# A change to a kernel

A Trainium2 kernel in raw Bass. Each change is traced through the code before it is run; then its result is given, and at the end why.

## The inputs

The reference program's inputs, by name, type and shape:

~~~text
x: float32 [2, 1024, 256]
cond_1024: float32 [2, 256]
L0_cond_Wx: float32 [256, 1024]
L0_cond_Wh: float32 [256, 1024]
L0_cond_b: float32 [1024]
L0_ffn_Wqkv: float32 [6, 256, 3072]
L0_ffn_q_scale: float32 [6, 64]
L0_ffn_k_scale: float32 [6, 64]
L0_ffn_Wo: float32 [6, 1024, 256]
L0_ffn_ln_g: float32 [6, 256]
L0_ffn_ln_b: float32 [6, 256]
L0_ffn_W1: float32 [6, 256, 1364]
L0_ffn_b1: float32 [6, 1364]
L0_ffn_W2: float32 [6, 682, 256]
L0_ffn_b2: float32 [6, 256]
~~~

## The kernel

This version passes the check below. Parts that the changes do not touch are left out, as marked.

~~~python
from contextlib import ExitStack
import concourse.bass as bass
from concourse import mybir
F32 = mybir.dt.float32
BF16 = mybir.dt.bfloat16
ALU = mybir.AluOpType
ACT = mybir.ActivationFunctionType
AX_X = mybir.AxisListType.X
P = 128
BATCH, SEQ, DIM = 2, 1024, 256
KT = DIM // P
DEPTH, HEADS, DHEAD, WINDOW = 6, 16, 64, 64
INNER = HEADS * DHEAD
# ... lines 14 to 20 left out
GATES = 4 * DIM
GM = GATES // P
QK_SCALE = 8.0
LN_EPS = 1e-5
NORM_FLOOR = 1e-24
# ... lines 26 to 30 left out
HC = KT * BATCH
XWC = GM * PARTS * BATCH
XW32 = GM * BATCH
SLOTS = 11
LAST_SLOTS = (10, 8)
LEAD = TILE + LAST_SLOTS[1]
STEPS = LEAD + (CHUNKS - 1) * TILE
GROUP = 10
GROUPS = -(-(STEPS - LEAD) // GROUP)
XBUF = 4
# ... lines 41 to 46 stand in the diff
class Tile:
    def __init__(self, it, k, c, l):
        self.it, self.k, self.c, self.l, self.b = it, k, c, l, k % BATCH
class Count:
    def __init__(self, sem, per, start=0):
        self.sem, self.per, self.start = sem, per, start
    def inc(self, ins):
        ins.then_inc(self.sem, 1)
    def wait(self, eng, tile, n, back=0):
        eng.wait_ge(self.sem, tile.it * (2 * self.per) + ((tile.k - back) * self.per + n + self.start))
def pairs(ap):
# ... lines 58 to 68 stand in the diff
        self.out_done, self.out_summed, self.gates_turned = sem("out_done"), sem("out_summed"), sem("gates_turned")
        self.uv_done, self.cell_done, self.cell_tanh = sem("uv_done"), sem("cell_done"), sem("cell_tanh")
        self.h_full, self.h_rest, self.h_parts = sem("h_full"), sem("h_rest"), sem("h_parts")
    def word(self, t, q):
        return self.hist[:, t % RING, :, q, :]
    def top(self, t, q):
        return self.hist[:, t % RING, :, q, :].bitcast(BF16)[:, :, 1:2 * BATCH:2]
    def parts(self, t, k, n=PARTS):
        return self.hist[:, t % RING, k, 0:n, :].rearrange("p q b -> p (q b)").bitcast(BF16)[:, 1:2 * n * BATCH:2]
    def on_pe(self, nc, pe, t, g, go, ident, xw):
        r, w = t % GROUP, PARTS * BATCH
        def column(m, n):
            bank, at = (go, r * KT + m) if m < KT else (g, r * (GM - KT) + m - KT)
            return bank[:, at * w:at * w + n]
        if r == 0:
# ... lines 84 to 86 left out
            for bank, lo, hi in ((g, KT, GM), (go, 0, KT)):
                nc.tensor.matmul(bank[:, 0:n * (hi - lo) * w].rearrange("p (s m q b) -> p s m q b", m=hi - lo, q=PARTS, b=BATCH)[:, :, :, 0, :],
                                 ident[:, :], xw[:, t:t + n, lo * BATCH:hi * BATCH].rearrange("p s (m b) -> p s m b", b=BATCH),
                                 start=True, stop=False, skip_group_check=True)
        pe.wait_ge(self.h_full, t + 1)
# ... lines 92 to 96 left out
        for m in self.LATER:
            for p in (1, 0):
                for k in range(KT):
                    last = nc.tensor.matmul(column(m, w), self.whp[:, p, k, m * P:(m + 1) * P], self.parts(t - 1, k),
                                            start=False, stop=(m in (GM - 1, KT - 1)), skip_group_check=True)
            if m == GM - 1:
                last.then_inc(self.gates_done, 1)
        last.then_inc(self.out_done, 1)
    def on_act(self, nc, act, t):
        act.wait_ge(self.gates_summed, t + 1)
        nc.scalar.activation(self.state[:, HC:4 * HC], self.gsum[:, HC:4 * HC], ACT.Tanh).then_inc(self.gates_act, 1)
        act.wait_ge(self.out_summed, t + 1)
        nc.scalar.activation(self.state[:, 0:HC], self.gsum[:, 0:HC], ACT.Tanh)
        self.act_cell(nc, act, t)
    def on_dve(self, nc, dve, t, g, go):
        r, w = t % GROUP, PARTS * BATCH
        def gate_sums(bk, lo, hi):
            n = hi - lo
            return nc.vector.tensor_reduce(self.gsum[:, lo * BATCH:hi * BATCH].rearrange("p (m b) -> p m b", b=BATCH),
                                           bk[:, r * n * w:(r + 1) * n * w].rearrange("p (m q b) -> p m b q", q=PARTS, b=BATCH), AX_X, ALU.add)
        dve.wait_ge(self.gates_done, t + 1)
        gate_sums(g, KT, GM).then_inc(self.gates_summed, 1)
# ... lines 119 to 125 left out
    def pe_step(self, nc, pe, t, g):
        pe.wait_ge(self.h_parts, t + 1)
        w = self.whp[:, :, :, :].rearrange("p q k (m j c) -> p q k j m c", j=QUADS, c=QUAD)
        for k in range(KT):
            for p in range(PARTS):
                for j in range(QUADS):
                    last = nc.tensor.matmul(g[j * QUAD:j * QUAD + PARTS * BATCH, 0:GM * QUAD].rearrange("p (m c) -> p m c", c=QUAD),
                                            self.parts(t - 1, k), w[:, p, k, j, :, :], start=(k == 0 and p == 0),
                                            stop=(k == KT - 1 and p == PARTS - 1), skip_group_check=True)
        last.then_inc(self.out_done, 1)
    def act_gates(self, nc, act, t):
        act.wait_ge(self.gates_summed, t + 1)
# ... lines 138 to 144 stand in the diff
    def dve_sum(self, nc, dve, t, rows):
        dve.wait_ge(self.gates_turned, t - LEAD + 1)
        nc.vector.tensor_reduce(self.gsum[:, :].rearrange("p (m b) -> p m b", b=BATCH),
                                rows[:, :, 0:BATCH + PARTS * BATCH].rearrange("p m (q b) -> p m b q", b=BATCH), AX_X, ALU.add).then_inc(self.gates_summed, 1)
    def dve_uv(self, nc, dve, t):
        state = self.state
        dve.wait_ge(self.gates_act, t + 1)
        nc.vector.scalar_tensor_tensor(self.uv[:, :], state[:, HC:3 * HC], 1.0, state[:, 3 * HC:5 * HC], ALU.add, ALU.mult).then_inc(self.uv_done, 1)
    def dve_cell(self, nc, dve, t):
        dve.wait_ge(self.uv_done, t + 1)
        nc.vector.scalar_tensor_tensor(self.state[:, 4 * HC:5 * HC], self.uv[:, HC:2 * HC], 0.5, self.uv[:, 0:HC],
# ... lines 156 to 162 stand in the diff
    def dve_third(self, nc, dve, t):
        dve.wait_ge(self.h_rest, t + 1)
        nc.vector.tensor_tensor(self.word(t, 2), self.word(t, 1), self.top(t, 1), ALU.subtract).then_inc(self.h_parts, 1)
def build_program(nc, x_cols, h0_cols, Wx, Wh, b_cols, Wqkv, qk_scales, Wo, W1, W2, layer_vecs, rotary, masks, identity, out):
    with ExitStack() as ctx:
        def sb(name, shape, dt=F32, c=ctx):
            return c.enter_context(nc.sbuf_tensor(name, shape, dt))
        def sem(name, c=ctx):
            return c.enter_context(nc.semaphore(name))
        ident = sb("ident", [P, P])
        vecs = sb("vecs", [P, DEPTH, 2 * FCH + 3 * KT])
        wqkv = sb("wqkv", [P, KT * 3 * INNER])
        wo = sb("wo", [P, INNER // P * DIM])
        w1 = sb("w1", [P, KT * FT * P])
        w2 = sb("w2", [P, FCH * DIM])
        wq_in = [sem(f"wq_in{c}") for c in range(6)]
        weights = [(w, src, sem(f"w_in{n}")) for n, (w, src) in enumerate(((wo, Wo), (w1, W1), (w2, W2)))]
        rot = sb("rot", [P, CHUNKS, 4 * DHEAD])
        scales = sb("scales", [P, 4 * DHEAD])
# ... lines 182 to 188 stand in the diff
        lstm_stage(nc, sb, sem, lstm, x_cols, h0_cols, Wx, Wh, b_cols, layer_vecs, identity, ident, vecs, wqkv, Wqkv, wq_in, weights, tables,
                   xw_dram, k_dram, v_dram)
        layer_stage(nc, sb, sem, lstm, x_cols, tables, ident, vecs, wqkv, Wqkv, wq_in, weights, xw_dram, k_dram, v_dram, out)
def lstm_stage(nc, sb0, sem0, lstm, x_cols, h0_cols, Wx, Wh, b_cols, layer_vecs, identity, ident, vecs, wqkv, Wqkv, wq_in, weights, tables,
               xw_dram, k_dram, v_dram):
    with ExitStack() as ctx:
        def sb(name, shape, dt=F32):
            return sb0(name, shape, dt, ctx)
        def sem(name):
            return sem0(name, ctx)
        xw = sb("xw", [P, SEQ, XW32])
        wh32 = sb("wh32", [P, KT, GATES])
        wx_sb = sb("wx_sb", [P, KT, GATES])
        xT = sb("xT", [P, KT, BATCH * SEQ])
        bias = sb("bias", [P, GM])
        zero_sb = sb("zero", [P, INNER])
# ... lines 205 to 211 stand in the diff
        zeroed, bias_ready, h_ready, spilled = sem("zeroed"), sem("bias_ready"), sem("h_ready"), sem("spilled")
        wh_chain, wh_split, h_chain0 = sem("wh_chain"), sem("wh_split"), sem("h_chain0")
        projected, xw_evac = sem("projected"), sem("xw_evac")
        MP = 2
        NB = SEQ // TILE
        NE = GM // MP
        NP = NB * NE
        MATMULS = MP * KT
        SPREAD = MATMULS * (NP - NE)
        SPELL = SPREAD + MATMULS
        assert SPELL <= LEAD
        def tokens(n):
            t0 = n // NE * TILE
            return slice(t0, t0 + TILE)
# ... lines 226 to 230 left out
        block = ctx.enter_context(nc.Block("lstm"))
# ... lines 232 to 234 left out
        def _(sp):
# ... lines 236 to 253 left out
            for l in range(DEPTH):
                for bt in range(BATCH):
                    sp.dma_start(k_dram[l, bt, :, :], zero[:, 0:HEADS // 2 * WINDOW]).then_inc(spilled, 16)
# ... lines 257 to 265 left out
        def _(pool):
            nc.gpsimd.memset(lstm.state[:, :], 0.0).then_inc(zeroed, 1)
            nc.gpsimd.memset(zero, 0.0).then_inc(zeroed, 1)
        @block.tensor
        def _(pe):
# ... lines 271 to 292 left out
            steps(lambda t, u: lstm.on_pe(nc, pe, t, ps[u], po[u], ident, xw), piece)
        @block.scalar
        def _(act):
            act.wait_ge(bias_ready, 1)
            def evacuate(n, half):
# ... lines 298 to 302 left out
                nc.scalar.activation(dst, src, ACT.Identity, bias=bias[:, m:m + 1], scale=1.0 if m // KT == 3 else 0.5).then_inc(xw_evac, 1)
# ... lines 304 to 309 left out
            steps(lambda t, u: lstm.on_act(nc, act, t), before)
        @block.vector
        def _(dve):
# ... lines 313 to 322 left out
            wh_link(nc.vector.tensor_scalar(wh32[:, :, 0:3 * DIM], wh32[:, :, 0:3 * DIM], 0.25, None, ALU.mult))
            wh_link(nc.vector.tensor_scalar(wh32[:, :, 3 * DIM:GATES], wh32[:, :, 3 * DIM:GATES], 0.5, None, ALU.mult))
# ... lines 325 to 327 left out
            nc.vector.tensor_scalar(bias[:, 0:3 * KT], bias[:, 0:3 * KT], 0.5, None, ALU.mult).then_inc(bias_ready, 1)
            wh_link(nc.vector.tensor_copy(whp[:, 1, :, :], wh32[:, :, :]))
            nc.vector.tensor_tensor(whp[:, 2, :, :], wh32[:, :, :], whp[:, 1, :, :], ALU.subtract).then_inc(wh_split, 1)
            link(nc.vector.tensor_scalar(lstm.word(-1, 0), pairs(h0[:, :]), 2.0, None, ALU.mult))
            link(nc.vector.tensor_tensor(lstm.word(-1, 1), lstm.word(-1, 0), lstm.top(-1, 0), ALU.subtract))
            link(nc.vector.tensor_tensor(lstm.word(-1, 2), lstm.word(-1, 1), lstm.top(-1, 1), ALU.subtract))
            dve.wait_ge(zeroed, 2)
            dve.sem_inc(lstm.h_full, 1)
            dve.sem_inc(lstm.h_parts, 1)
            dve.sem_inc(h_ready, 1)
            steps(lambda t, u: lstm.on_dve(nc, dve, t, ps[u], po[u]), lambda n, i: None)
def layer_stage(nc, sb0, sem0, lstm, x_cols, tables, ident, vecs, wqkv_, Wqkv, wq_in, weights, xw_dram, k_dram, v_dram, out):
    with ExitStack() as ctx:
        def sb(name, shape, dt=F32):
            return sb0(name, shape, dt, ctx)
        def sem(name):
            return sem0(name, ctx)
        HALF = DHEAD // 2
        HG = 4
# ... lines 347 to 357 left out
        xw32 = sb("xw32", [P, XBUF, GROUP, XW32])
        turns = sb("turns", [P, 3, SEED, GM, BATCH + QUAD])
        rot, scales, mask2, rotary, qk_scales, masks, cst_in, sc_in = tables
        rotl = sb("rotl", [P, BATCH, 4, DHEAD])
        vec = sb("vec", [P, 2 * FCH + 3 * KT])
        raw = sb("raw", [P, 4, 512])
        sq = sb("sq", [P, 4, 512])
        qk = sb("qk", [P, 4, 512])
        turned = sb("turned", [P, 2, 512])
# ... lines 367 to 378 stand in the diff
        pr = sb("pr", [P, 4, 512])
        pT = sb("pT", [P, 4, 512])
        oT = sb("oT", [P, INNER // P, TILE])
        moments = sb("moments", [P, 6])
        mv = sb("mv", [P, 2])
        rsd = sb("rsd", [P, 1])
        xn = sb("xn", [P, DIM])
        xnT = sb("xnT", [P, KT, TILE])
        gel = sb("gel", [P, FCH, TILE])
        u = sb("u", [P, FCH, TILE])
        def pb(name):
            return ctx.enter_context(nc.psum_tensor(name, [P, 512], F32))
# ... lines 391 to 397 stand in the diff
        vec_in, xo_half, xo_sum = sem("vec_in"), sem("xo_half"), [sem("xo_sum0"), sem("xo_sum1")]
        pe_passed, pool_passed, dve_passed, sp_passed = sem("pe_passed"), sem("pool_passed"), sem("dve_passed"), sem("sp_passed")
        pe_mm = Count(sem("pe_mm"), 6)
        act_mm = Count(sem("act_mm"), 6, 12)
        pe_tt = Count(sem("pe_tt"), 4, 8)
        act_tt = Count(sem("act_tt"), 4, 8)
        pe_st = Count(sem("pe_st"), 4, 8)
        act_st = Count(sem("act_st"), 4)
        bits_set, act_mask = sem("bits_set"), Count(sem("act_mask"), 4)
        pe_pt = Count(sem("pe_pt"), 7)
        act_pt = Count(sem("act_pt"), 5)
        pe_dd = Count(sem("pe_dd"), 2, 4)
        act_dd = Count(sem("act_dd"), 2)
        pe_out = Count(sem("pe_out"), 2)
        pe_ft = Count(sem("pe_ft"), 1)
        pe_gate = Count(sem("pe_gate"), 6)
        pe_val = Count(sem("pe_val"), 5)
# ... lines 415 to 421 stand in the diff
        nb_in = Count(sem("nb_in"), 4)
        inv_done = Count(sem("inv_done"), 4)
        pr_in = Count(sem("pr_in"), 4)
# ... lines 425 to 431 stand in the diff
        norm_in = Count(sem("norm_in"), 4)
        vup_in = Count(sem("vup_in"), 2)
        rstd_in = Count(sem("rstd_in"), 1)
        rotl_in = Count(sem("rotl_in"), 1, 2)
        edge_in = Count(sem("edge_in"), 2, 4)
        edge_b_in = Count(sem("edge_b_in"), 1)
        k_in, v_in = [sem("k_in0"), sem("k_in1")], [sem("v_in0"), sem("v_in1")]
        kept_out = [sem("kept_out0"), sem("kept_out1")]
        def head_of(q, n):
            return 8 * (q // 2) + q % 2 + 2 * n
        def heads(ap, n=8): return ap.rearrange("p (h d) -> p h d", h=n)
# ... lines 443 to 446 left out
        def columns(bank, j, n=1): return bank[:, j * TILE:(j + n) * TILE]
# ... lines 448 to 454 left out
        class Steps:
            def __init__(self, first, n):
                self.first, self.n, self.at = first, n, {}
# ... lines 458 to 466 left out
        def passes(eng, slot, prologue=None):
# ... lines 468 to 473 left out
                    slot(Tile(it, k, c, l), y, Steps(first_step(c, l, k, False), SLOTS if recur else 0), False, False)
            def last_layer(c, it, recur):
                l = DEPTH - 1
                for k in range(2):
                    y = Tile(it, 1, c, l) if k == 0 else Tile(it, 2, c + 1, 0) if recur else None
                    slot(Tile(it, k, c, l), y, Steps(first_step(c, l, k, True), LAST_SLOTS[k] if recur else 0), True, not recur)
            for c in range(CHUNKS):
                recur = c < CHUNKS - 1
# ... lines 482 to 488 stand in the diff
            def passed():
                sp.sem_inc(sp_passed, 1)
            def load_kept(y):
                pe_dd.wait(sp, y, 2, back=2)
                passed()
                stores_done(sp, y, 4)
                passed()
                sp.dma_start(kT[:, y.b, :, 2 * WINDOW:3 * WINDOW],
# ... lines 497 to 506 left out
            def load_piece(c, l):
                passed()
                cols = slice(c * KT * 512, (c + 1) * KT * 512)
# ... lines 510 to 561 left out
            sp.wait_ge(cleared, NCLEAR)
# ... lines 563 to 573 left out
            for c in range(CHUNKS):
                recur = c < CHUNKS - 1
                for l in range(DEPTH - 1):
                    layer(c, l, c * DEPTH + l, recur)
                last_layer(c, c * DEPTH + (DEPTH - 1), recur)
            for b in range(BATCH):
                sp.wait_ge(stored[b], (CHUNKS + 1) * 16)
                sp.wait_ge(kept_out[b], CHUNKS * DEPTH * 32 + 64)
        @block.gpsimd
# ... lines 583 to 589 stand in the diff
            pool.wait_ge(cleared, NCLEAR)
            pool.wait_ge(cst_in, 32)
            def passed():
                pool.sem_inc(pool_passed, 1)
            def table(c, b):
                rotl_in.inc(nc.gpsimd.tensor_tensor(rotl[:, b:b + 1, :, :].rearrange("p o a d -> p o (a d)"), rot[:, bass.ds(c, 1), :],
                                                    scales[:, :].rearrange("p (o n) -> p o n", o=1), ALU.mult))
            def seed(n):
                g, at = n * SEED // GROUP, n * SEED % GROUP
# ... lines 599 to 602 left out
                if n >= 3:
                    pool.wait_ge(lstm.gates_summed, LEAD + (n - 2) * SEED)
# ... lines 605 to 613 left out
            def slot(x, y, steps, last, final):
# ... lines 615 to 619 left out
                def turn(y, c, a):
# ... lines 621 to 624 left out
                        if c >= 2:
                            qk_in.wait(pool, y, c - 1)
                        else:
                            qk_in.wait(pool, y, c + 3, back=1)
                    src = raw[:, c, :].rearrange("p (h a d) -> p h a d", a=2, d=HALF)
                    dst = turned[:, c % 2, :].rearrange("p (h a d) -> p h a d", a=2, d=HALF)
                    tab = rotl[:, y.b, 2 * (c % 2) + 1:2 * (c % 2) + 2, :].rearrange("p o (a d) -> p o a d", a=2)
                    ins = nc.gpsimd.tensor_tensor(dst[:, :, a, :], src[:, :, 1 - a, :], tab[:, :, a, :].broadcast_to([P, 8, HALF]), ALU.mult)
                    if a == 1:
# ... lines 634 to 642 stand in the diff
                    passed()
                    cols = slice((c - 4) * 512, (c - 3) * 512)
                    vup_in.inc(nc.gpsimd.tensor_copy(va[0:WINDOW, y.b, cols], vb[0:WINDOW, y.b, cols]))
                @present
                def rot_table(x):
                    if final:
                        return
                    turn_in.wait(pool, x, 4)
                    passed()
# ... lines 652 to 665 left out
                    if x.k == 0:
                        nc.gpsimd.tensor_copy(vec[:, :], vecs[:, bass.ds(x.l, 1), :].rearrange("p a n -> p (a n)")).then_inc(vec_in, 1)
                    edge_b_in.inc(nc.gpsimd.tensor_copy(xb[:, x.b, KT - 1, 0:1], edges_b[:, bass.ds(x.l, 1), x.b]))
                @present
                def edge_b_keep(x):
                    at_in.wait(pool, x, 2)
                    passed()
                    edge_b_in.wait(pool, x, 1)
                    passed()
# ... lines 675 to 682 stand in the diff
                    turn(y, 0, 1)
                    turn(y, 1, 0)
                    turn(y, 1, 1)
                    turn(y, 2, 0)
                    edge_a(x)
                    norm(y, 0)
                    turn(y, 2, 1)
                    norm(y, 1)
                    edge_b(x)
# ... lines 692 to 723 left out
        def _(pe):
# ... lines 725 to 727 left out
            pe.wait_ge(cleared, NCLEAR)
            pe.wait_ge(bank_clear, 1)
            pe.wait_ge(cst_in, 32)
            def slot(x, y, steps, last, final):
                def recur():
                    t, i = steps.next("recur")
                    if t is not None:
                        lstm.pe_step(nc, pe, t, gates)
# ... lines 736 to 751 left out
                def turn_qk(y, c):
# ... lines 753 to 757 left out
                    for j in range(4):
                        last_ins = nc.tensor.transpose(columns(tt, j), qk[:, c, j * P:(j + 1) * P], ident[:, :])
                    pe_tt.inc(last_ins)
                @present
                def scores(x, h):
# ... lines 763 to 767 left out
                    for n in range(HG):
                        pair = 4 * h + n
                        for p in range(2):
                            lo = DHEAD * p
                            for w in range(2):
                                keys = kT[lo:lo + DHEAD, x.b, pair, :].rearrange("p (c x) -> p c x", x=WINDOW)
                                keys = keys[:, 0:3:2, :] if w == 0 else keys[:, 0:2, :]
                                last_ins = nc.tensor.matmul(st[p][w * WINDOW:(w + 1) * WINDOW, n * TILE:(n + 1) * TILE].rearrange("p (c x) -> p c x", x=WINDOW),
                                                            qT[lo:lo + DHEAD, x.b, pair, w * WINDOW:(w + 1) * WINDOW], keys,
# ... lines 777 to 790 left out
                def values(x, h):
# ... lines 792 to 797 left out
                    for n in range(HG):
                        for w, v in ((0, va), (1, vb)):
                            for p in range(2):
                                q, lo = 2 * h + p, DHEAD * p
                                head, at = head_of(q, n), n * TILE + w * WINDOW
                                last_ins = nc.tensor.matmul(dd[lo:lo + DHEAD, at:at + WINDOW], v[:, x.b, head * DHEAD:(head + 1) * DHEAD],
# ... lines 804 to 838 left out
                def w1_rows(bank, at, tile, starts):
                    for k in range(KT):
                        last_ins = nc.tensor.matmul(columns(bank, at), w1[:, k, tile * P:(tile + 1) * P], xnT[:, k, :],
# ... lines 842 to 844 left out
                def w1_gate(x, j):
# ... lines 846 to 849 left out
                    bank, at = (st[0], j) if j < 4 else (st[1], j - 4)
                    pe_gate.inc(w1_rows(bank, at, FULL + j, j == 0))
                @present
                def w1_val(x, j):
                    if j == 0:
                        act_dd.wait(pe, x, 2)
                    bank, at = (dd, j) if j < 4 else (st[1], j - 2)
                    pe_val.inc(w1_rows(bank, at, j, j == 0))
# ... lines 858 to 977 left out
            def prologue():
                for p in range(2):
                    ins = nc.tensor.matmul(st[p][:, :].rearrange("p (g n) -> p g n", g=HG), ident[:, :],
                                           ident[:, :].rearrange("p (o n) -> p o n", o=1).broadcast_to([P, HG, TILE]), start=True, stop=True)
# ... lines 982 to 984 left out
        def _(act):
# ... lines 986 to 988 left out
            act.wait_ge(cleared, NCLEAR)
# ... lines 990 to 994 left out
            def slot(x, y, steps, last, final):
                def gate_tanh():
                    t, i = steps.next("gate_tanh")
                    if t is not None:
                        lstm.act_gates(nc, act, t)
                def cell_tanh():
                    t, i = steps.next("cell_tanh")
                    if t is not None:
                        lstm.act_cell(nc, act, t)
# ... lines 1004 to 1009 left out
                def raw_copy(y, c):
                    act_mm.inc(copy(raw[:, c, :], mm[c % 2][:, :]))
# ... lines 1012 to 1019 left out
                def take_turned(y, c):
                    pe_tt.wait(act, y, c + 1)
                    src = tt[:, :].rearrange("p (j t) -> p j t", j=4)
                    pairs_ = slice((c // 2) * 4, (c // 2) * 4 + 4)
# ... lines 1024 to 1030 left out
                def exp(x, q, n):
# ... lines 1032 to 1034 left out
                    ins = nc.scalar.activation(pr[:, q, n * TILE:(n + 1) * TILE], columns(st[q % 2], n), ACT.Exp, bias=nb[:, at:at + 1],
                                               scale=qn[:, x.b, head:head + 1], accum_out=den[:, at:at + 1])
# ... lines 1037 to 1039 left out
                def mask_seed(x, q):
# ... lines 1041 to 1047 left out
                    act_mask.inc(copy(st[q % 2][:, :].rearrange("p (g n) -> p g n", g=HG), mask2[:, n:n + 1, :].broadcast_to([P, HG, TILE])))
# ... lines 1049 to 1057 left out
                def normalised(x, k):
# ... lines 1059 to 1062 left out
                    ins = copy(xnT[:, k, :], columns(pt, k), bias=vcol(LNB + k), scale=vcol(LNG + k))
# ... lines 1064 to 1066 left out
                def gelu(x, j):
# ... lines 1068 to 1071 left out
                    bank, at = (st[0], j) if j < 4 else (st[1], j - 4)
                    to, of = (slice(0, P), slice(0, P)) if j < FULL else (slice(0, FTAIL), slice(FGATE, FGATE + FTAIL))
                    act_gel.inc(nc.scalar.activation(gel[to, j, :], columns(bank, at)[of, :], ACT.Gelu, bias=vec[of, B1G + j:B1G + j + 1]))
                if steps.n:
# ... lines 1076 to 1080 left out
                    cell_tanh()
# ... lines 1082 to 1090 left out
                    cell_tanh()
# ... lines 1092 to 1100 left out
                    cell_tanh()
# ... lines 1102 to 1109 left out
                    cell_tanh()
# ... lines 1111 to 1116 left out
                    cell_tanh()
                    take_o(x, 1)
                    gate_tanh()
                    cell_tanh()
                    take_v(y, 4)
                    gate_tanh()
                    cell_tanh()
# ... lines 1124 to 1127 left out
                    cell_tanh()
# ... lines 1129 to 1134 left out
                    cell_tanh()
# ... lines 1136 to 1139 left out
                    cell_tanh()
# ... lines 1141 to 1144 left out
                    cell_tanh()
# ... lines 1146 to 1187 left out
                    gelu(x, 5)
                    take_turned(y, 2)
                    mask_seed(y, 0)
                    take_turned(y, 3)
                    take_v(y, 4)
                    take_v(y, 5)
                    mask_seed(y, 1)
            passes(act, slot, prologue)
        @block.vector
# ... lines 1197 to 1203 stand in the diff
                t0 = c * TILE % RING
                for k in range(KT):
                    x_in.inc(nc.vector.tensor_scalar(own(xa, b, k), lstm.hist[:, t0:t0 + TILE, k, 0, b], 0.5, None, ALU.mult))
            def prologue():
                from_history(0, 0)
                from_history(0, 1)
            def slot(x, y, steps, last, final):
                def one(part, f, *a):
                    t, i = steps.next(part)
                    if t is not None:
                        f(nc, dve, t, *a)
                def gate_turn():
                    t, i = steps.next("gate_turn")
                    if t is not None:
                        if (t - LEAD) % SEED == 0:
                            dve.wait_ge(xw_taken, (t - LEAD) // SEED + 1)
                        lstm.dve_turn(nc, dve, t, gates, rows_of(t))
                def gate_sum():
                    t, i = steps.next("gate_sum")
                    if t is not None:
                        lstm.dve_sum(nc, dve, t, rows_of(t))
                def uv(): one("uv", lstm.dve_uv)
                def cell(): one("cell", lstm.dve_cell)
                def h_full(): one("h_full", lstm.dve_full)
                def h_rest(): one("h_rest", lstm.dve_rest)
                def h_third(): one("h_third", lstm.dve_third)
                @present
                def rot_mul(y, c):
                    if c == 0:
                        rotl_in.wait(dve, y, 1, back=2)
                    pe_tt.wait(dve, y, c + 1, back=1)
                    act_mm.wait(dve, y, c + 1)
                    tab = rotl[:, y.b, 2 * (c % 2):2 * (c % 2) + 1, :]
                    nc.vector.tensor_tensor(heads(qk[:, c, :]), heads(raw[:, c, :]), tab.broadcast_to([P, 8, DHEAD]), ALU.mult)
                @present
# ... lines 1239 to 1248 stand in the diff
                    if c % 2:
                        fin_done.inc(ins)
                    else:
                        qk_in.inc(ins)
                @present
                def fin_scale(y, c):
                    fin_done.wait(dve, y, c // 2 + 1)
                    norm_in.wait(dve, y, c + 1)
                    hs = slice(8 * (c // 2), 8 * (c // 2) + 8)
                    dst = heads(qk[:, c, :])
                    qk_in.inc(nc.vector.tensor_tensor(dst, dst, kn[:, hs].rearrange("p (h o) -> p h o", o=1).broadcast_to([P, 8, DHEAD]), ALU.mult))
                @present
                def row_max(x, q):
                    pe_st.wait(dve, x, q + 1)
                    max_done.inc(nc.vector.tensor_reduce(mx[:, HG * q:HG * q + HG], heads(st[q % 2][:, :], HG), AX_X, ALU.max))
                @present
                def row_bias(x, q):
                    max_done.wait(dve, x, q + 1)
                    norm_in.wait(dve, x, 2 * (q // 2) + 1)
                    hs = slice(HG * q, HG * q + HG)
                    nb_in.inc(nc.vector.scalar_tensor_tensor(nb[:, hs], mx[:, hs], -1.0, qn[:, x.b, head_of(q, 0):head_of(q, HG - 1) + 1:2], ALU.mult, ALU.mult))
                @present
                def row_inv(x, q):
                    act_st.wait(dve, x, q + 1)
                    hs = slice(HG * q, HG * q + HG)
                    inv_done.inc(nc.vector.reciprocal(rden[:, hs], den[:, hs]))
                @present
                def row_scale(x, q):
                    inv_done.wait(dve, x, q + 1)
                    dst = heads(pr[:, q, :], HG)
                    pr_in.inc(nc.vector.tensor_tensor(dst, dst, rden[:, HG * q:HG * q + HG].rearrange("p (h o) -> p h o", o=1).broadcast_to([P, HG, TILE]), ALU.mult))
                @present
                def add_attention(x, m):
                    if m == 0:
                        pe_out.wait(dve, x, KT)
                    at_in.inc(nc.vector.tensor_tensor(own(xb, x.b, m), columns(st[0], m), own(xa, x.b, m), ALU.add))
                @present
                def stats(x):
                    pe_ft.wait(dve, x, 1)
                    stats_done.inc(nc.vector.bn_stats(moments[:, :], st[1][:, DIM:2 * DIM]))
                @present
                def aggr(x):
# ... lines 1291 to 1300 stand in the diff
                    xn_in.inc(nc.vector.tensor_scalar(xn[:, :], st[1][:, DIM:2 * DIM], mv[:, 0:1], rsd[:, 0:1], ALU.subtract, ALU.mult))
                @present
                def mult(x, j):
                    if j < 4:
                        act_gel.wait(dve, x, j + 1)
                        if j == 0:
                            pe_val.wait(dve, x, 5)
                    elif j == 4:
                        act_gel.wait(dve, x, 6)
                    w = P if j < FULL else FTAIL
                    bank, at = (dd, j) if j < 4 else (st[1], 2 if j == 4 else 1)
                    dve_mul.inc(nc.vector.scalar_tensor_tensor(u[0:w, j, :], columns(bank, at)[0:w, :], vec[0:w, B1A + j:B1A + j + 1], gel[0:w, j, :],
                                                               ALU.add, ALU.mult))
                @present
                def add_ffn(x, m):
                    if m == 0:
                        pe_pt.wait(dve, x, 7)
                    if not last:
                        if m == 0:
                            edge_in.wait(dve, x, 2)
                        x_in.inc(nc.vector.scalar_tensor_tensor(own(xa, x.b, m), columns(pt, m), vcol(B2 + m), own(xb, x.b, m), ALU.add, ALU.add))
# ... lines 1322 to 1324 left out
                    nc.vector.scalar_tensor_tensor(xo[:, x.b, m, :], columns(pt, m), vcol(B2 + m), own(xb, x.b, m), ALU.add, ALU.add).then_inc(xo_half, 1)
                    if m == KT - 1:
                        dve.wait_ge(xres_in[x.b], x.c * 16 + 16)
                        dve.wait_ge(xo_half, x.c * (2 * KT) + KT * (x.b + 1))
                        for j in range(KT):
                            nc.vector.tensor_tensor(xo[:, x.b, j, :], xo[:, x.b, j, :], xres[:, x.b, j, :], ALU.add).then_inc(xo_sum[x.b], 1)
                if steps.n:
# ... lines 1332 to 1338 left out
                    h_full()
# ... lines 1340 to 1351 left out
                    h_full()
# ... lines 1353 to 1363 left out
                    h_full()
                    h_rest()
                    h_third()
                    row_bias(x, 3)
                    rot_mul(y, 1)
                    row_inv(x, 2)
                    gate_turn()
                    gate_sum()
                    row_scale(x, 2)
# ... lines 1373 to 1379 stand in the diff
                    row_scale(x, 3)
                    rot_mul(y, 2)
                    gate_turn()
                    gate_sum()
                    rot_sum(y, 1)
# ... lines 1385 to 1391 stand in the diff
                    rot_sum(y, 2)
                    gate_turn()
                    gate_sum()
                    fin_scale(y, 1)
                    uv()
                    cell()
                    add_attention(x, 0)
                    add_attention(x, 1)
                    h_full()
                    h_rest()
# ... lines 1402 to 1408 stand in the diff
                    uv()
                    cell()
                    h_full()
                    h_rest()
                    h_third()
                    rot_mul(y, 3)
                    rot_sum(y, 3)
                    gate_turn()
                    gate_sum()
                    uv()
                    cell()
                    h_full()
                    h_rest()
                    h_third()
                    fin_add(y, 2)
# ... lines 1424 to 1432 stand in the diff
                    h_third()
                    mult(x, 0)
                    mult(x, 1)
                    mult(x, 2)
                    mult(x, 3)
                    gate_turn()
                    gate_sum()
                    mult(x, 4)
                    uv()
                    cell()
                    mult(x, 5)
                    h_full()
# ... lines 1445 to 1452 left out
                    add_ffn(x, 1)
                    h_full()
                    h_rest()
                    h_third()
                else:
                    row_max(x, 0)
                    row_bias(x, 0)
                    row_max(x, 1)
                    row_bias(x, 1)
# ... lines 1462 to 1468 stand in the diff
                    fin_add(y, 0)
                    row_max(x, 2)
                    row_bias(x, 2)
                    row_max(x, 3)
                    row_bias(x, 3)
                    rot_mul(y, 1)
                    row_inv(x, 2)
                    row_scale(x, 2)
# ... lines 1477 to 1498 stand in the diff
                    mult(x, 1)
                    mult(x, 2)
                    mult(x, 3)
                    mult(x, 4)
                    mult(x, 5)
                    add_ffn(x, 0)
                    add_ffn(x, 1)
                if last and final:
                    dve.wait_ge(xo_sum[x.b], x.c * KT + KT)
# ... lines 1508 to 1512 left out
def rotary_tables(np):
    half = np.arange(0, DHEAD, 2, dtype=np.float32)
    inv_freq = (1.0 / np.float32(10000.0) ** (half / np.float32(DHEAD))).astype(np.float32)
# ... lines 1516 to 1518 left out
    base = (half + np.float32(0.4 * DHEAD)) / np.float32(1.4 * DHEAD)
    power = (t - SEQ // 2) / np.float32(WINDOW // 2)
    scale = (base[None, :] ** power[:, None]).astype(np.float32)
    scale = np.concatenate([scale, scale], -1)
    sign = np.concatenate([-np.ones(DHEAD // 2), np.ones(DHEAD // 2)]).astype(np.float32)
    cos, sin = np.cos(freqs), np.sin(freqs) * sign
    return np.stack([QK_SCALE * cos * scale, QK_SCALE * sin * scale, cos / scale, sin / scale], 1).astype(np.float32)
def band_masks(np):
    i, j = np.arange(WINDOW)[:, None], np.arange(WINDOW)[None, :]
    own, before = np.where(j <= i, 0.0, MASKED), np.where(j >= i, 0.0, MASKED)
# ... lines 1529 to 1531 left out
def kernel(x, cond_1024, L0_cond_Wx, L0_cond_Wh, L0_cond_b, L0_ffn_Wqkv, L0_ffn_q_scale, L0_ffn_k_scale, L0_ffn_Wo,
# ... lines 1533 to 1549 left out
    def gates(w):
# ... lines 1551 to 1562 left out
    swap = lambda v: np.roll(v, DHEAD // 2, -1)
# ... lines 1564 to 1566 left out
    given = {
        "x_cols": rows(xh.transpose(2, 0, 1).reshape(DIM, BATCH * SEQ)),
        "h0_cols": flat(rows(np.asarray(cond_1024).T)),
        "Wx": rows(gates(L0_cond_Wx)), "Wh": rows(gates(L0_cond_Wh)), "b_cols": cols(gates(L0_cond_b)),
# ... lines 1571 to 1582 left out
~~~

## The check

Each version is built for the chip and then run in the instruction-level simulator with its race detector on. The run must end, and the outputs must be finite and agree with the reference within bounds. A version can fail by a data race, a semaphore race, a deadlock, NaN or inf, wrong values, a read of memory that it has not written, or a refusal by the build. The simulator fills memory that was never written with NaN and refuses most reads of bytes that still belong to an earlier tile.

## Change 1, to the kernel above

~~~diff
--- before.py
+++ after.py
@@ -41,6 +41,7 @@
 PAD = 24
 RING = 2 * TILE
 SEED = GROUP // 2
+TCELL_AT, MAX_AT = 256, 288
 QUAD = 32
 QUADS = P // QUAD
 assert 2 * (DEPTH - 1) * SLOTS + sum(LAST_SLOTS) == TILE and LEAD + GROUPS * GROUP <= SEQ + PAD and GROUP * GM * PARTS * BATCH <= 512
@@ -58,11 +59,12 @@
     return ap.rearrange("p (a b) -> p a b", b=BATCH)
 class Lstm:
     LATER = [*range(KT, GM), *range(KT)]
-    def __init__(self, sb, sem):
+    def __init__(self, sb, sem, bank):
+        self.bank = bank
         self.whp = sb("whp", [P, PARTS, KT, GATES], BF16)
         self.state = sb("state", [P, 5 * HC])
         self.uv = sb("uv", [P, 2 * HC])
-        self.tcell = sb("tcell", [P, HC])
+        self.tcell = bank[:, TCELL_AT:TCELL_AT + HC]
         self.gsum = sb("gsum", [P, GM * BATCH])
         self.hist = sb("hist", [P, RING, KT, PARTS, BATCH])
         self.gates_done, self.gates_summed, self.gates_act = sem("gates_done"), sem("gates_summed"), sem("gates_act")
@@ -138,7 +140,7 @@
         nc.scalar.activation(self.state[:, 0:4 * HC], self.gsum[:, 0:4 * HC], ACT.Tanh).then_inc(self.gates_act, 1)
     def act_cell(self, nc, act, t):
         act.wait_ge(self.cell_done, t + 1)
-        nc.scalar.activation(self.tcell[:, :], self.state[:, 4 * HC:5 * HC], ACT.Tanh, scale=0.5).then_inc(self.cell_tanh, 1)
+        nc.scalar.activation(self.tcell, self.state[:, 4 * HC:5 * HC], ACT.Tanh, scale=0.5).then_inc(self.cell_tanh, 1)
     def dve_turn(self, nc, dve, t, g, rows):
         dve.wait_ge(self.out_done, t + 1)
         nc.vector.transpose(rows[:, :, BATCH:BATCH + QUAD], g[:, 0:GM * QUAD].rearrange("p (m c) -> p m c", c=QUAD)).then_inc(self.gates_turned, 1)
@@ -156,7 +158,7 @@
                                        ALU.mult, ALU.add).then_inc(self.cell_done, 1)
     def dve_full(self, nc, dve, t):
         dve.wait_ge(self.cell_tanh, t + 1)
-        nc.vector.scalar_tensor_tensor(self.word(t, 0), pairs(self.state[:, 0:HC]), 1.0, pairs(self.tcell[:, :]), ALU.add, ALU.mult).then_inc(self.h_full, 1)
+        nc.vector.scalar_tensor_tensor(self.word(t, 0), pairs(self.state[:, 0:HC]), 1.0, pairs(self.tcell), ALU.add, ALU.mult).then_inc(self.h_full, 1)
     def dve_rest(self, nc, dve, t):
         dve.wait_ge(self.h_full, t + 2)
         nc.vector.tensor_tensor(self.word(t, 1), self.word(t, 0), self.top(t, 0), ALU.subtract).then_inc(self.h_rest, 1)
@@ -182,7 +184,7 @@
         mask2 = sb("mask2", [P, 2, TILE])
         cst_in, sc_in = sem("cst_in"), sem("sc_in")
         tables = (rot, scales, mask2, rotary, qk_scales, masks, cst_in, sc_in)
-        lstm = Lstm(sb, sem)
+        lstm = Lstm(sb, sem, ctx.enter_context(nc.psum_tensor("gates", [P, 512], F32)))
         xw_dram = nc.dram_tensor("xw_sums", (P, (SEQ + PAD) * XW32), F32, kind="Internal").ap()
         k_dram = nc.dram_tensor("k_windows", (DEPTH, BATCH, P, HEADS // 2 * WINDOW), F32, kind="Internal").ap()
         v_dram = nc.dram_tensor("v_windows", (DEPTH, BATCH, WINDOW, INNER), F32, kind="Internal").ap()
@@ -205,7 +207,7 @@
         zero = zero_sb[:, :]
         h0 = sb("h0", [P, HC])
         whp = lstm.whp
-        ps = [ctx.enter_context(nc.psum_tensor(f"gates{i}", [P, 512], F32)) for i in range(2)]
+        ps = [ctx.enter_context(nc.psum_tensor(f"sums{i}", [P, 512], F32)) for i in range(2)]
         pj = [ctx.enter_context(nc.psum_tensor(f"proj{i}", [P, 512], F32)) for i in range(2)]
         po = [ctx.enter_context(nc.psum_tensor(f"out_gate{i}", [P, 512], F32)) for i in range(2)]
         const_in, wx_in, wh_in, h0_in, xt_in, xt_rest = sem("const_in"), sem("wx_in"), sem("wh_in"), sem("h0_in"), sem("xt_in"), sem("xt_rest")
@@ -367,12 +369,10 @@
         ss = sb("ss", [P, BATCH, 4, 8])
         qn = sb("qn", [P, BATCH, HEADS])
         kn = sb("kn", [P, HEADS])
-        power = sb("power", [P, 8])
         va = sb("va", [P, BATCH, INNER])
         vb = sb("vb", [P, BATCH, INNER])
         qT = sb("qT", [P, BATCH, HEADS // 2, TILE])
         kT = sb("kT", [P, BATCH, HEADS // 2, 3 * WINDOW])
-        mx = sb("mx", [P, HEADS])
         nb = sb("nb", [P, HEADS])
         den = sb("den", [P, HEADS])
         rden = sb("rden", [P, HEADS])
@@ -391,7 +391,8 @@
         mm = [pb("mm0"), pb("mm1")]
         tt, pt, dd = pb("tt"), pb("pt"), pb("dd")
         st = [pb("st0"), pb("st1")]
-        gates = pb("gates")
+        gates = lstm.bank
+        mx = gates[:, MAX_AT:MAX_AT + HEADS]
         cleared = sem("cleared")
         xres_in, stored = [sem("xres_in0"), sem("xres_in1")], [sem("stored0"), sem("stored1")]
         xw_in, xw_taken, bank_clear = [sem(f"xw_in{n}") for n in range(XBUF)], sem("xw_taken"), sem("bank_clear")
@@ -415,7 +416,6 @@
         act_gel = Count(sem("act_gel"), 6, 12)
         dve_mul = Count(sem("dve_mul"), 6, 12)
         sum_done = Count(sem("sum_done"), 4)
-        ss_in = Count(sem("ss_in"), 4)
         fin_done = Count(sem("fin_done"), 2)
         qk_in = Count(sem("qk_in"), 4, 8)
         max_done = Count(sem("max_done"), 4)
@@ -425,7 +425,6 @@
         at_in = Count(sem("at_in"), 2)
         stats_done = Count(sem("stats_done"), 1)
         aggr_done = Count(sem("aggr_done"), 1)
-        var_in = Count(sem("var_in"), 1)
         xn_in = Count(sem("xn_in"), 1)
         x_in = Count(sem("x_in"), 2, 4)
         turn_in = Count(sem("turn_in"), 4)
@@ -482,7 +481,7 @@
                 for l in range(DEPTH - 1):
                     layer(c, l, c * DEPTH + l, recur)
                 last_layer(c, c * DEPTH + (DEPTH - 1), recur)
-        NCLEAR = 5
+        NCLEAR = 4
         block = ctx.enter_context(nc.Block("layers"))
         @block.sync
         def _(sp):
@@ -583,7 +582,6 @@
         def _(pool):
             nc.gpsimd.memset(edges_a[:, :, :], 0.0).then_inc(cleared, 1)
             nc.gpsimd.memset(edges_b[:, :, :], 0.0).then_inc(cleared, 1)
-            nc.gpsimd.memset(power[:, :], -0.5).then_inc(cleared, 1)
             nc.gpsimd.memset(xa[:, :, KT - 1, 0:1], 0.0).then_inc(cleared, 1)
             nc.gpsimd.memset(u[:, FULL, :], 0.0).then_inc(cleared, 1)
             pool.sem_inc(edge_in.sem, edge_in.start)
@@ -634,9 +632,9 @@
                         turn_in.inc(ins)
                 @present
                 def norm(y, c):
-                    ss_in.wait(pool, y, c + 1)
+                    sum_done.wait(pool, y, c + 1)
                     hs = slice(8 * (c // 2), 8 * (c // 2) + 8)
-                    norm_in.inc(nc.gpsimd.tensor_tensor(qn[:, y.b, hs] if c % 2 == 0 else kn[:, hs], ss[:, y.b, c, :], power[:, 0:8], ALU.pow))
+                    norm_in.inc(nc.gpsimd.tensor_scalar(qn[:, y.b, hs] if c % 2 == 0 else kn[:, hs], ss[:, y.b, c, :], NORM_FLOOR, -0.5, ALU.max, ALU.pow))
                 @present
                 def v_copy(y, c):
                     act_mm.wait(pool, y, c + 1)
@@ -675,8 +673,8 @@
                     nc.gpsimd.tensor_copy(edges_b[:, bass.ds(x.l, 1), x.b], xb[:, x.b, KT - 1, ROW - 1:ROW])
                 @present
                 def rstd(x):
-                    var_in.wait(pool, x, 1)
-                    rstd_in.inc(nc.gpsimd.tensor_tensor(rsd[:, :], mv[:, 1:2], power[:, 0:1], ALU.pow))
+                    aggr_done.wait(pool, x, 1)
+                    rstd_in.inc(nc.gpsimd.tensor_scalar(rsd[:, :], mv[:, 1:2], LN_EPS, -0.5, ALU.add, ALU.pow))
                 if steps.n:
                     rot_table(x)
                     turn(y, 0, 0)
@@ -1197,7 +1195,7 @@
         def _(dve):
             dve.sem_inc(qk_in.sem, qk_in.start)
             dve.sem_inc(dve_mul.sem, dve_mul.start)
-            nc.vector.memset(gates[:, :], 0.0).then_inc(bank_clear, 1)
+            nc.vector.memset(gates[:, 0:GM * QUAD], 0.0).then_inc(bank_clear, 1)
             dve.wait_ge(cleared, NCLEAR)
             def from_history(c, b):
                 dve.wait_ge(lstm.h_full, c * TILE + TILE + 1)
@@ -1239,10 +1237,6 @@
                 def rot_sum(y, c):
                     sum_done.inc(nc.vector.tensor_reduce(ss[:, y.b, c, :], heads(sq[:, c, :]), AX_X, ALU.add))
                 @present
-                def rot_floor(y, c):
-                    sum_done.wait(dve, y, c + 1)
-                    ss_in.inc(nc.vector.tensor_scalar(ss[:, y.b, c, :], ss[:, y.b, c, :], NORM_FLOOR, None, ALU.max))
-                @present
                 def fin_add(y, c):
                     turn_in.wait(dve, y, c + 1)
                     ins = nc.vector.tensor_tensor(qk[:, c, :], qk[:, c, :], turned[:, c % 2, :], ALU.add)
@@ -1291,10 +1285,6 @@
                     stats_done.wait(dve, x, 1)
                     dve.sem_inc(dve_passed, 1)
                     aggr_done.inc(nc.vector.bn_aggr(mv[:, :], moments[:, :]))
-                @present
-                def var(x):
-                    aggr_done.wait(dve, x, 1)
-                    var_in.inc(nc.vector.tensor_scalar(mv[:, 1:2], mv[:, 1:2], LN_EPS, None, ALU.add))
                 @present
                 def standardise(x):
                     rstd_in.wait(dve, x, 1)
@@ -1373,7 +1363,6 @@
                     uv()
                     row_inv(x, 3)
                     cell()
-                    rot_floor(y, 0)
                     h_full()
                     h_rest()
                     h_third()
@@ -1385,7 +1374,6 @@
                     uv()
                     cell()
                     h_full()
-                    rot_floor(y, 1)
                     h_rest()
                     h_third()
                     fin_add(y, 1)
@@ -1402,7 +1390,6 @@
                     h_third()
                     stats(x)
                     aggr(x)
-                    var(x)
                     gate_turn()
                     gate_sum()
                     standardise(x)
@@ -1424,9 +1411,7 @@
                     fin_add(y, 3)
                     gate_turn()
                     gate_sum()
-                    rot_floor(y, 2)
                     uv()
-                    rot_floor(y, 3)
                     cell()
                     h_full()
                     h_rest()
@@ -1462,7 +1447,6 @@
                     rot_mul(y, 0)
                     rot_sum(y, 0)
                     row_inv(x, 0)
-                    rot_floor(y, 0)
                     row_scale(x, 0)
                     row_inv(x, 1)
                     row_scale(x, 1)
@@ -1477,22 +1461,18 @@
                     row_inv(x, 3)
                     row_scale(x, 3)
                     rot_sum(y, 1)
-                    rot_floor(y, 1)
                     fin_add(y, 1)
                     rot_mul(y, 2)
                     rot_sum(y, 2)
-                    rot_floor(y, 2)
                     fin_scale(y, 1)
                     fin_add(y, 2)
                     add_attention(x, 0)
                     add_attention(x, 1)
                     stats(x)
                     aggr(x)
-                    var(x)
                     standardise(x)
                     rot_mul(y, 3)
                     rot_sum(y, 3)
-                    rot_floor(y, 3)
                     fin_add(y, 3)
                     fin_scale(y, 3)
                     mult(x, 0)
~~~

### Trace

1. The diff, hunk by hunk.
- Constants: `TCELL_AT, MAX_AT = 256, 288`.
- `Lstm.__init__` takes a PSUM bank. `tcell` becomes its columns 256 to 259, since HC = 2*2 = 4.
- `act_cell` and `dve_full` use the new AP.
- `build_program` allocates the PSUM tensor "gates"; the LSTM stage renames its own pair to "sums0/1".
- Layer stage: `power` and SBUF `mx` go. `gates = lstm.bank`, and `mx` is its columns 288 to 303.
- Semaphores `ss_in` and `var_in` go. NCLEAR goes from 5 to 4, with the `power` memset.
- `norm` waits `sum_done` and does max then pow on Pool. `rstd` waits `aggr_done` and does add then pow.
- The bank memset shrinks to columns 0:256.
- `rot_floor` and `var` and their calls are removed from both DVE branches.

2. PSUM space. LSTM stage: gates 1, sums 2, proj 2, out_gate 2, which is 7 banks. Layer stage: mm 2, tt, pt, dd, st 2, gates, which is 8. Both fit 8 banks. The column ranges are 0:256 (GM*QUAD = 8*32), 256:260 and 288:304, all disjoint and within 512.

3. Operand legality. `act_cell` writes fp32 to PSUM from ScalarE. `dve_full` has one PSUM input (`tcell`) and one SBUF input. `row_bias` reads `mx` from PSUM and `qn` from SBUF. `row_max` reads st and writes `mx`, both PSUM, with one tensor input. Each VectorE instruction keeps at most one PSUM tensor input. The Pool instructions touch only `ss`, `qn`, `kn`, `mv` and `rsd`, all SBUF.

4. Clearing. The remaining memsets with `cleared` are edges_a, edges_b, xa and u: four, equal to NCLEAR = 4. Does the narrower memset leave a first read of unwritten bytes? `dve_turn` reads `g[:, 0:GM * QUAD]`, exactly 0:256. `tcell` is written by `act_cell` before `cell_tanh` lets `dve_full` read it. `mx` is written by `row_max` before `row_bias` passes `max_done`. Closed.

5. Pool arithmetic. `norm(y, c)` waits `sum_done` at c+1, which `rot_sum(y, c)` raises in order c = 0..3, per = 4. The floor and the power give the same value as before. `rstd` computes (var + 1e-5)^-0.5 after `aggr_done`, and `standardise` reads `mv[:, 0:1]` and `rsd` after `rstd_in`. A later `bn_aggr` is behind `standardise`, which waited for Pool's read. Values and ordering hold here.

6. `tcell` against PE. PE step t writes the bank after `h_parts` reaches t+1, raised by `dve_third(t-1)`. That follows `h_rest`, `h_full` and so `dve_full(t-1)`'s read of `tcell`. ACT writes `tcell` for t after `cell_done` t+1, whose chain passes gates_act, gates_summed, gates_turned and out_done of t. PE and `tcell` are therefore ordered in both directions.

7. `mx` against PE: is each `mx` access kept off the bank while PE writes it? The recurrent DVE branch prints `h_full()`, `h_rest()`, `h_third()`, `row_bias(x, 3)`, `rot_mul(y, 1)`, `row_inv(x, 2)`, `gate_turn()`. `h_third` for step t-1 raises `h_parts` to t+1. PE's `pe_step` waits `pe.wait_ge(self.h_parts, t + 1)` and writes `g[j * QUAD:..., 0:GM * QUAD]` in all four quadrants. DVE at that moment runs `row_bias(x, 3)`, reading columns 300 to 303 on 128 partitions of the same bank. No wait for `nb_in` stands in `pe_step`.

8. Could a hidden PE wait order them? `row_bias(x, 3)` raises only `nb_in`, which feeds `exp(x, 3, n)`, then `act_st` 4, then `row_inv(x, 3)`, and that stands after the next `gate_turn()`. A PE wait on scaled probabilities of q = 3 before the step would block `gate_turn` for ever. The PE slot body is left out, so a wait on `act_st` 4 itself cannot be excluded from print, but the printed wait of the step does not give one. The Trainium skill's PSUM page says that a TensorE write together with a VectorE read in one bank and quadrant raises a collision even at disjoint columns. The former `mx` in SBUF had no such neighbour.

9. `mx` against ACT. `cell()` raises `cell_done`, and ACT then writes `tcell` in this bank; any DVE `row_max` or `row_bias` placed between `cell()` and `h_full()` would meet it. Most of those placements are left out (lines 1332 to 1363), so this stays undecided.

10. Waits lost with `rot_floor`. It held `sum_done.wait(dve, y, c + 1)`, a DVE wait on `rot_sum`'s completion, and so behind `rot_mul(y, c)`, which has no increment. `fin_add(y, c)` reads `qk[:, c, :]` that `rot_mul` wrote. In the recurrent branch, `rot_mul(y, 2)` is followed by `gate_turn` and `gate_sum`, whose `gates_turned` wait covers it when a step exists. `rot_mul(y, 3)` also has a `gate_sum` before `fin_add(y, 3)`.

11. Non-recurrent branch, c = 0 and 1. `rot_mul(y, 0)` is followed by `row_inv(x, 0)` and `row_scale(x, 0)`, which waits `inv_done` from a later DVE instruction. `rot_mul(y, 1)` is followed by `row_inv(x, 2)` and `row_scale(x, 2)`. Both are covered.

12. Non-recurrent branch, c = 3. The sequence is now `rot_mul(y, 3)`, `rot_sum(y, 3)`, `fin_add(y, 3)`. `fin_add` waits `turn_in` 4, from Pool's turn of c = 3, which waits `qk_in` at 2 (`fin_scale(y, 1)`), issued before `rot_mul(y, 3)`. Nothing printed in this DVE sequence waits for a DVE completion after `rot_mul(y, 3)`, so the read of `qk[:, 3, :]` is unordered with its write unless Pool's order, left out here, covers it. The removed `rot_floor(y, 3)` stood after `rot_sum(y, 3)` and ordered exactly this.

13. Same branch, c = 2: `rot_mul(y, 2)`, `rot_sum(y, 2)`, `fin_scale(y, 1)`, `fin_add(y, 2)`. `fin_scale(y, 1)` waits `fin_done` 1 and `norm_in` 2, both from work before `rot_mul(y, 2)`. Of the waits printed in `turn`, `turn_in` 3 needs only `qk_in` 1. This is uncovered. The Trainium skill's VectorE page states that the DRAIN does not make a same-engine read-after-write safe; it notes that an intervening operation removed the measured stale read, yet no semaphore orders this pair. These come only in the last chunk, where `recur` is false.

14. Weighing. Counts, space, operands and values hold. The fault met first is the bank conflict in the recurrent slots: DVE's `mx` read in the gates bank beside `pe_step`'s writes. Behind it stand the unordered `qk` reads at c = 2 in the last chunk, certain from printed lines. Both are unordered accesses, so the forecast is a data race.

Verdict before the run: it fails with a data race (chance of passing: 4 in 100).

### Result

The version was refused by the build.

~~~text
AssertionError: tensor_scalar on nc.gpsimd: op0=max and op1=pow must each be one of bypass, add, subtract, mult, max, min, is_equal, is_gt, is_ge, is_le, is_lt, the Pool engine's TENSOR_SCALAR op set (neuron-cc: NCC_IXCG966 "Instruction engine check failed (Pool)"; a bit-vector op pair is a Vector-engine-only form there, NCC_IBIR766). not_equal and the bit-vector ops run on nc.vector.tensor_scalar; divide, pow, mod and abs_max on neither engine's tensor_scalar
  line 469, in passes: slot(None, Tile(0, 0, 0, 0), Steps(0, 0), False, False)
  line 708, in slot: norm(y, 0)
  line 452, in g: f(tile, *a)
  line 637, in norm: norm_in.inc(nc.gpsimd.tensor_scalar(qn[:, y.b, hs] if c % 2 == 0 else kn[:, hs], ss[:, y.b, c, :], NORM_FLOOR, -0.5, ALU.max, ALU.pow))
~~~

## Trying a fix

The build refuses `norm(y, 0)` in the first slot: op0=max is in Pool's `tensor_scalar` set, op1=pow is not, and the message allows pow on neither engine's `tensor_scalar`. `rstd` pairs add with pow, the same slip. The change merged each floor with its power; before, Pool's `tensor_tensor` took the power from `power`. A repair needs that tile and two ordered Pool instructions, which keeps `rot_floor` and `var` off DVE. Steps 12 and 13 show the lost `sum_done` wait; with no x in the first slot, the covers of step 11 vanish too. `fin_add` takes the wait, except recurrent c = 0, where the order is not printed. Step 7's PE write beside `row_bias` likely collides, so `mx` returns to SBUF.

~~~diff
--- before.py
+++ after.py
@@ -42,5 +42,5 @@
 RING = 2 * TILE
 SEED = GROUP // 2
-TCELL_AT, MAX_AT = 256, 288
+TCELL_AT = 256
 QUAD = 32
 QUADS = P // QUAD
@@ -370,4 +370,5 @@
         qn = sb("qn", [P, BATCH, HEADS])
         kn = sb("kn", [P, HEADS])
+        power = sb("power", [P, 8])
         va = sb("va", [P, BATCH, INNER])
         vb = sb("vb", [P, BATCH, INNER])
@@ -393,5 +394,5 @@
         st = [pb("st0"), pb("st1")]
         gates = lstm.bank
-        mx = gates[:, MAX_AT:MAX_AT + HEADS]
+        mx = sb("mx", [P, HEADS])
         cleared = sem("cleared")
         xres_in, stored = [sem("xres_in0"), sem("xres_in1")], [sem("stored0"), sem("stored1")]
@@ -417,4 +418,5 @@
         dve_mul = Count(sem("dve_mul"), 6, 12)
         sum_done = Count(sem("sum_done"), 4)
+        ss_in = Count(sem("ss_in"), 4)
         fin_done = Count(sem("fin_done"), 2)
         qk_in = Count(sem("qk_in"), 4, 8)
@@ -426,4 +428,5 @@
         stats_done = Count(sem("stats_done"), 1)
         aggr_done = Count(sem("aggr_done"), 1)
+        var_in = Count(sem("var_in"), 1)
         xn_in = Count(sem("xn_in"), 1)
         x_in = Count(sem("x_in"), 2, 4)
@@ -482,5 +485,5 @@
                     layer(c, l, c * DEPTH + l, recur)
                 last_layer(c, c * DEPTH + (DEPTH - 1), recur)
-        NCLEAR = 4
+        NCLEAR = 5
         block = ctx.enter_context(nc.Block("layers"))
         @block.sync
@@ -583,4 +586,5 @@
             nc.gpsimd.memset(edges_a[:, :, :], 0.0).then_inc(cleared, 1)
             nc.gpsimd.memset(edges_b[:, :, :], 0.0).then_inc(cleared, 1)
+            nc.gpsimd.memset(power[:, :], -0.5).then_inc(cleared, 1)
             nc.gpsimd.memset(xa[:, :, KT - 1, 0:1], 0.0).then_inc(cleared, 1)
             nc.gpsimd.memset(u[:, FULL, :], 0.0).then_inc(cleared, 1)
@@ -634,6 +638,8 @@
                 def norm(y, c):
                     sum_done.wait(pool, y, c + 1)
+                    ss_in.inc(nc.gpsimd.tensor_scalar(ss[:, y.b, c, :], ss[:, y.b, c, :], NORM_FLOOR, None, ALU.max))
+                    ss_in.wait(pool, y, c + 1)
                     hs = slice(8 * (c // 2), 8 * (c // 2) + 8)
-                    norm_in.inc(nc.gpsimd.tensor_scalar(qn[:, y.b, hs] if c % 2 == 0 else kn[:, hs], ss[:, y.b, c, :], NORM_FLOOR, -0.5, ALU.max, ALU.pow))
+                    norm_in.inc(nc.gpsimd.tensor_tensor(qn[:, y.b, hs] if c % 2 == 0 else kn[:, hs], ss[:, y.b, c, :], power[:, 0:8], ALU.pow))
                 @present
                 def v_copy(y, c):
@@ -675,5 +681,7 @@
                 def rstd(x):
                     aggr_done.wait(pool, x, 1)
-                    rstd_in.inc(nc.gpsimd.tensor_scalar(rsd[:, :], mv[:, 1:2], LN_EPS, -0.5, ALU.add, ALU.pow))
+                    var_in.inc(nc.gpsimd.tensor_scalar(mv[:, 1:2], mv[:, 1:2], LN_EPS, None, ALU.add))
+                    var_in.wait(pool, x, 1)
+                    rstd_in.inc(nc.gpsimd.tensor_tensor(rsd[:, :], mv[:, 1:2], power[:, 0:1], ALU.pow))
                 if steps.n:
                     rot_table(x)
@@ -1239,4 +1247,6 @@
                 @present
                 def fin_add(y, c):
+                    if c or not steps.n:
+                        sum_done.wait(dve, y, c + 1)
                     turn_in.wait(dve, y, c + 1)
                     ins = nc.vector.tensor_tensor(qk[:, c, :], qk[:, c, :], turned[:, c % 2, :], ALU.add)
~~~

Each Pool `tensor_scalar` now has one allowed operation, and pow runs in the form that passed before. `ss_in` and `var_in` order the in-place floors before their reads; five memsets match `NCLEAR`. Every new DVE wait follows its `rot_sum` in the printed order. Remaining risks are `tcell` in the gates bank, which steps 4 and 6 found ordered, and a semaphore race on `sum_done`, now waited on by Pool. Passing is more likely than not. Chance of passing: 72 in 100.

The patched version passed the check.

The run confirms that the split forms build and that the whole version passes; it was not run on a chip. The patch cures the refusal. Of the two in-place instructions that it orders, only the one before the `ss_in` wait is a floor; the one before the `var_in` wait adds `LN_EPS`. The patch brings back `power`, `ss_in` and `var_in`. It gives up `mx` in the bank, a hunk that rests on PE lines left out. That hunk and the `sum_done` wait were never tested alone. The cover lost in the first slot rests on `present`, also left out. An increment on `rot_mul` itself, awaited in `fin_add`, would order the `qk` pair too.

## Why change 1 failed

The deciding rule comes from the message: an op code is legal only for a given instruction on a given engine, and Pool's `tensor_scalar` takes `max` and `add` but not `pow`. Before the change the floor and the addition of `LN_EPS` ran on nc.vector as `tensor_scalar` with one op each, and Pool took the power by `tensor_tensor` against a tensor filled with -0.5, so no `tensor_scalar` held `pow`. The build stopped before it reached `rstd`.

On a chip. The build refuses this version, so no program exists and nothing reaches a chip.

The trace in hindsight. The gap is in step 3. It checked the Pool instructions only for memory, "all SBUF", and step 5 checked `max` then `pow` only for value. Neither asked whether `tensor_scalar` on Pool accepts `pow`. The printed hint was the removed pair: `tensor_scalar` with `ALU.max` on nc.vector, and `tensor_tensor(..., power[:, 0:8], ALU.pow)`, an odd construction if a scalar exponent were allowed.

Step 14 said that the operands hold, which repeats the gap of step 3, and forecast a data race although the build refuses the version before any run. No run tested the second faults that it named: the patched version moves `mx` back to SBUF, away from the bank sharing of steps 7 to 9, and adds a `sum_done` wait in `fin_add` for the `qk` pairs of steps 12 and 13, so its pass shows neither that they were faults nor that they were not. It keeps `tcell` in the bank. Step 14 also called the `qk` reads certain from printed lines, while the Pool order of the non-recurrent branch, on which the `turn_in` waits of steps 12 and 13 depend, is left out of the print.

Step 11 did not look at the opening slot, which the message shows to have no `x`. There the covers that it counts, `row_scale(x, 0)` and `row_scale(x, 2)`, are likely skipped. Step 13's "only in the last chunk", which step 14 repeats, is too narrow: the message shows the opening slot with `Steps(0, 0)`, so that it takes the non-recurrent branch as well.

To carry over. When a change fuses two operations into one `tensor_scalar` or moves one to another engine, check each op code against that instruction's op set on that engine, not only the memory and the value. A constant tensor used where an immediate would do is a reason to ask whether the immediate form exists.
